# Two layers of cross-attention with gated and quantised feed-forward steps

A Trainium2 kernel in raw Bass, and a series of changes to it. Each change is traced through the code, then its result is given.

The first block builds keys and values for both layers: context rows land in `cx`, the PE transposes them into PSUM, and ScalarE and VectorE split them into fp16 high and low parts (`c0h`, `c0l`, `c1`). Six of the eight key and value weight items are split the same way by `kv_high` and `kv_low`, the last two by Pool. For each of `NG` groups the PE makes `KVT` tiles into a ring of `RING` = 4 PSUM banks; ScalarE takes each tile's high part, VectorE its low part, and the sync engine stores them to DRAM. The first group's context arrives in two halves through `turn_half` and `split_half`, the later groups through DMA transposes. A second block runs attention and feed-forward per batch; explicit semaphore counts order all engines.

## The inputs

The reference program's inputs, by name, type and shape:

~~~text
x: float32 [32, 256, 256]
ctx_768: float32 [32, 77, 192]
L0_xattn_Wq: float32 [256, 1024]
L0_xattn_Wk: float32 [192, 1024]
L0_xattn_Wv: float32 [192, 1024]
L0_xattn_Wo: float32 [1024, 256]
L0_xattn_bo: float32 [256]
L0_ffn_w_gate: int32 [768, 256]
L0_ffn_w_up: int32 [768, 256]
L0_ffn_w_down: int32 [256, 768]
L1_xattn_Wq: float32 [256, 1024]
L1_xattn_Wk: float32 [192, 1024]
L1_xattn_Wv: float32 [192, 1024]
L1_xattn_Wo: float32 [1024, 256]
L1_xattn_bo: float32 [256]
L1_ffn_rhs: float32 [256, 256]
~~~

## The kernel

This version passes the check below. Parts that the changes do not touch are left out, as marked.

~~~python
from contextlib import ExitStack
import numpy as np
import concourse.bass as bass
from concourse import mybir
ALU = mybir.AluOpType
ACT = mybir.ActivationFunctionType
F32 = mybir.dt.float32
F32R = mybir.dt.float32r
F16 = mybir.dt.float16
I32 = mybir.dt.int32
AX_X = mybir.AxisListType.X
P = 128
HEADS, DH = 16, 64
UNITS = 4
HPU = HEADS // UNITS
PPU = HPU // 2
EPS = 1e-5
INT8_MAX = 127.0
MAGIC = 1.5 * 2.0 ** 23
def xattn_ffn_kernel(nc, x, ctx, wq0, wk0, wv0, wo0, bo0, w_gate, w_up, w_down,
                     wq1, wk1, wv1, wo1, bo1, rhs, out):
    B, NQ, D = x.shape
    NK, DC = ctx.shape[1], ctx.shape[2]
    INNER = HEADS * DH
    HID = w_gate.shape[0]
    QT = NQ // P
    KT = D // P
    MT = INNER // P
    HC = HID // P
    HALF = MT // 2
    DCR = DC - P
    TOK = B * NK
    HB = 4
    HG = HB * NK
    GRP = 2 * HG
    NG = TOK // GRP
    SUB = [(0, P), (P, P), (2 * P, HG - 2 * P)]
    VR = (GRP + P - 1) // P
    SUBV = [(t * P, min(P, GRP - t * P)) for t in range(VR)]
    assert NG * GRP == TOK and DCR == 64 and KT == 2 and QT == 2 and HC == 6
    NB = 2 * B
    G_SCALE = 0.5 / INT8_MAX
    W_UP = 64.0
    Q_DOWN, O_DOWN = DH ** -0.5 / W_UP, 1.0 / W_UP
    H_UP = 0.5
    HID_SCALE = 0.5 * H_UP / INT8_MAX ** 2
    FFN_SCALE = 1.0 / (H_UP * INT8_MAX)
    stack = ExitStack()
    with stack:
        def sb(name, shape, dt, where=stack):
            return where.enter_context(nc.sbuf_tensor(name, shape, dt))
        def sem(name):
            return stack.enter_context(nc.semaphore(name))
        keys_d = [nc.dram_tensor(f"keys_{l}", (P, B, 2, 2, HALF, NK), F16).ap() for l in range(2)]
        vals_d = [nc.dram_tensor(f"vals_{l}", (2, TOK, INNER), F16).ap() for l in range(2)]
        mid_d = nc.dram_tensor("mid_x", (B, NQ, D), F32).ap()
        nrm_d = nc.dram_tensor("mid_n", (B, NQ, D), F32).ap()
# ... lines 58 to 77 left out
        psum = stack.enter_context(nc.psum_tensor("psum", [P, 8, 512], F32))
# ... lines 79 to 85 left out
        SC = psum[:, 0:2, 0:HPU * NK]
        OV = psum[:, 4, :].rearrange("p (a q) -> p a q", q=NQ)
        OA = psum[:, 5, :].rearrange("p (t d) -> p t d", d=D)
        RG = [psum[:, i, :].rearrange("p (a q) -> p a q", q=NQ) for i in (6, 7, 2, 3)]
        FIRST = psum[:, 0, :].rearrange("p (a q) -> p a q", q=NQ)
# ... lines 91 to 99 left out
        r_sp = x_pair[:, 1, 0:P]
        kf_h = [[sb(f"w{k}{i}_h{l}", [P, INNER], F16, early) for l in range(2)] for k in "kv" for i in range(2)]
        kf_l = [[sb(f"w{k}{i}_l{l}", [P, INNER], F16, early) for l in range(2)] for k in "kv" for i in range(2)]
        cx_all = sb("cx", [P, 2 * 3 * 2 * P], F32, early)
        cx = [cx_all[:, i * 6 * P:(i + 1) * 6 * P].rearrange("p (t c) -> p t c", t=3) for i in range(2)]
        cg = cx_all[:, 0:VR * DC].rearrange("p (t c) -> p t c", t=VR)
        cx16 = sb("cx16", [P, 3, VR, P], F16, early)
        ct = [sb(f"ct{i}", [P, 3, VR * P], F16, early) for i in range(2)]
        c0h, c0l, c1 = ([ct[i][:, k, :] for i in range(2)] for k in range(3))
        c1t = sb("c1t", [P, HG], F16, early)
        qo_land = sb("qo_land", [P, 2, INNER], F32, early)
        int_land = sb("int_land", [P, 6, HID], I32, early)
# ... lines 112 to 115 left out
        s_k = [sem(f"s_k{j}") for j in range(8)]
        s_kh = sem("s_kh")
        s_kl = sem("s_kl")
        s_kp = sem("s_kp")
        s_ri = [sem(f"s_ri{i}") for i in range(6)]
# ... lines 121 to 130 left out
        kv_items = []
        for l, (wk, wv) in enumerate(((wk0, wv0), (wk1, wv1))):
            for k, w in ((0, wk), (2, wv)):
                kv_items.append(([(w[0:P, :], 0, P)], kf_h[k][l][:, :], kf_l[k][l][:, :], P))
                kv_items.append(([(w[P:DC, :], 0, DCR), (w[P:DC, :], DCR, DCR)],
                                 kf_h[k + 1][l][:, :], kf_l[k + 1][l][:, :], P))
        kv_raw = 2 * [raw[:, 0, :], raw[:, 1, :], raw_f2[:, 0:INNER], x_pair[:, :, :].rearrange("p i c -> p (i c)")]
        qo_items = []
        for l, (wq, wo) in enumerate(((wq0, wo0), (wq1, wo1))):
            for k in range(2):
                qo_items.append((wq[k * P:(k + 1) * P, :], wq_h[l][:, k, :], wq_l[l][:, k, :], W_UP))
# ... lines 142 to 147 left out
                src = w[a * 3 * P:(a + 1) * 3 * P, :].rearrange("(t p) d -> p t d", p=P)
                turned.append((src, [wT[:, k, a * 3 * P:(a + 1) * 3 * P].rearrange("p (t q) -> p t q", q=P)
                                     for k in range(KT)]))
        for a in range(KT):
            turned.append((w_down[a * P:(a + 1) * P, :], [wdT[:, :, a * P:(a + 1) * P]]))
        NQO, NT = len(qo_items), len(turned)
        qo_raw = 2 * [qo_land[:, 0, :], qo_land[:, 1, :], raw[:, 0, :], raw[:, 1, :]]
        s_cx = [sem(f"s_cx{i}") for i in range(2)]
        s_ct = sem("s_ct")
        s_cxd = sem("s_cxd")
        s_cg, s_cgh, s_cgl, s_ctd = sem("s_cg"), sem("s_cgh"), sem("s_cgl"), sem("s_ctd")
        s_wd = [sem(f"s_wd{j}") for j in range(6)]
        s_ch = sem("s_ch")
        s_cl = sem("s_cl")
        s_kv = sem("s_kv")
        s_kvh = sem("s_kvh")
        s_kvf = sem("s_kvf")
        s_sk = [sem(f"s_sk{i}") for i in range(2)]
        s_sv = [sem(f"s_sv{t}") for t in range(VR)]
        HALVES = INNER // 512
        KVL = 2 * MT + VR * HALVES
        KVT = 2 * KVL
        RING = 4
        assert KVT % RING == 0
        def kv_tiles():
            for l in range(2):
                for half in range(2):
                    for m in range(MT):
                        yield l, "k", m, half
                for t in range(VR):
                    for hf in range(HALVES):
                        yield l, "v", t, hf
        def kv_bank(j, kind, a):
            if kind == "k":
                return psum[:, 2 + j % RING, 0:HG]
            return psum[0:SUBV[a][1], 2 + j % RING, 0:512]
        def kv_source(j, kind, a):
            o = kv_bank(j, kind, a)
            return o.rearrange("p (b k) -> p b k", k=NK) if kind == "k" else o
        def kv_place(part, kind, a, b):
            if kind == "k":
                return ks[b][:, :, a // HALF, part, a % HALF, :]
            return vs[0:SUBV[a][1], part, a, b * 512:(b + 1) * 512]
        def after(eng, s, count):
            if not (isinstance(count, int) and count <= 0):
                eng.wait_ge(s, count)
# ... lines 194 to 204 left out
        def home(b):
            return 1 if b in (1, 3) else 0
        def turned_rows(b, part):
            return xT[home(b)][:, :, part, :, :]
        def batch_of(ap, b):
            return ap[bass.ds(b, 1)].rearrange("o p t d -> (o p) t d")
        def load_keys(sp, g, b, l):
            for a in range(2):
                rows = slice(a * DH, (a + 1) * DH)
                sp.dma_start(kb[g][rows, a].rearrange("p r m k -> p (r m k)"),
                             keys_d[l][rows, b, g].rearrange("p r m k -> p (r m k)")).then_inc(s_kb[g], 16)
        def turn_rows(sp, b, like):
            sp.wait_ge(s_x16l, b)
# ... lines 218 to 235 left out
        def queries(pe, u, l, b, o, halved):
            for a in range(PPU):
                w = slice((u * PPU + a) * P, (u * PPU + a + 1) * P)
                oo = o[:, a, :].rearrange("p (t q) -> p t q", q=P)
                terms = [(ww, part, k) for k in range(KT) for ww, part in
                         ((wq_h[l], 0), (wq_h[l], 1), (wq_l[l], 0))]
                for q, (ww, part, k) in enumerate(terms):
                    last = product(pe, oo, ww[:, k, w], xT[home(b)][:, :, part, k, :], halved, start=(q == 0),
                                   stop=(q == len(terms) - 1))
            last.then_inc(s_q, 1)
        def high(act, dst, src, scale=1.0):
            return act.activation(dst, src, ACT.Copy, scale=scale)
        def normalise(act, dst, src, rs, k, s_done):
            for t in range(QT):
                act.activation(dst[:, t, :], src[:, t, :], ACT.Identity, scale=rs[:, t:t + 1],
                               bias=nmr[k][:, t:t + 1]).then_inc(s_done, 1)
        def cast_rows(act, b):
            act.wait_ge(s_xn, QT * (b + 1))
            after(act, s_xd, 16 * (b - 1))
            high(act, x16[:, :, 0, :], xn).then_inc(s_x16h, 1)
        def low(dve, dst, src, hi):
            return dve.tensor_tensor(dst, src, hi, ALU.subtract)
        def low_q(dve, i, src):
            return dve.scalar_tensor_tensor(out=qT_l[i][:, :, :], in0=src, scalar=Q_DOWN, in1=qT_h[i][:, :, :],
                                            op0=ALU.mult, op1=ALU.subtract)
        def spreads(dve, src, st, s_done):
            for t in range(QT):
                dve.bn_stats(st[:, t, :], src[:, t, :]).then_inc(s_done, 1)
# ... lines 264 to 270 left out
        def shift(dve, k, mv, rs, count):
            dve.wait_ge(s_inv[k], count)
            dve.scalar_tensor_tensor(out=nmr[k][:, :], in0=mv[:, :, 0], scalar=-1.0, in1=rs[:, :],
                                     op0=ALU.mult, op1=ALU.mult).then_inc(s_nmr[k], 1)
        def low_rows(dve, b):
            dve.wait_ge(s_x16h, b)
            low(dve, x16[:, :, 1, :], xn, x16[:, :, 0, :]).then_inc(s_x16l, 1)
        def inverse(pool, k, ve, rs, count):
            pool.wait_ge(s_var[k], count)
            pool.tensor_tensor(rs[:, :], ve[:, :], half_neg[:, :], ALU.pow).then_inc(s_inv[k], 1)
        CONVERT_AT = {(1, 16): 0, (1, 20): 1, (1, 42): 2, (1, 46): 3, (2, 16): 4, (2, 20): 5}
        QO_AT = {(0, 43): 0, (0, 47): 1, (1, 6): 2, (1, 24): 3, (1, 50): 4, (2, 6): 5, (2, 24): 6, (3, 43): 7}
        QO_LOW_AT = {(i, j + 1): k for (i, j), k in QO_AT.items()}
        WEIGHT_AT = {5: 2, 9: 3, 17: 4, 20: 5}
        WEIGHTS_AFTER = {(1, 0, 2): 0, (1, 0, 3): 1, (1, 1, 4): 2, (2, 0, 0): 3, (2, 0, 3): 5}
        SPLIT_AT = {29: 0, 33: 1}
        with nc.Block() as block:
            @block.sync
            def _(sp):
                def load_half(n):
                    for (t0, rows), t in zip(SUB, range(3)):
                        src = ctx_t[n * HG + t0:n * HG + t0 + rows, :]
                        sp.dma_start(cx[n][0:rows, t, 0:DC], src).then_inc(s_cx[n], 16)
                def load_group(g):
                    t1 = (VR - 1) * P
                    src = ctx_t[g * GRP:(g + 1) * GRP, :]
                    sp.dma_start(cg[:, 0:VR - 1, :], src[0:t1, :].rearrange("(t p) c -> p t c", p=P)).then_inc(s_cg, 16)
                    sp.dma_start(cg[0:GRP - t1, VR - 1, :], src[t1:GRP, :]).then_inc(s_cg, 16)
                def turn_group(g):
                    sp.wait_ge(s_cgl, 2 * g)
                    after(sp, s_kv, (g - 1) * KVT)
                    sp.dma_start_transpose(ct[g % 2][:, :, :].rearrange("p r (t q) -> p (r t) q", q=P),
                                           cx16[:, :, :, :].rearrange("p r t c -> p (r t c)")).then_inc(s_ctd, 16)
                def turn_weights(j):
                    sp.wait_ge(s_int, j + 1)
                    dsts = turned[j][1]
                    n = HID // len(dsts)
                    for k, dst in enumerate(dsts):
                        sp.dma_start_transpose(dst, w16[j % 4][:, k * n:(k + 1) * n]).then_inc(s_wd[j], 16)
                def load_item(j):
                    for src, p0, n in kv_items[j][0]:
                        sp.dma_start(kv_raw[j][p0:p0 + n, :], src).then_inc(s_k[j], 16)
                load_half(0)
                load_item(0)
                load_item(1)
                load_half(1)
                for j in range(2, 4):
                    load_item(j)
                for j in range(4, 8):
                    sp.wait_ge(s_kl, j - 3)
                    load_item(j)
                    if j == 5:
                        sp.wait_ge(s_ct, 4)
                        load_group(1)
                for l, bo in enumerate((bo0, bo1)):
                    src = bo.rearrange("(o d) -> o d", o=1).to_broadcast([P, D])
                    sp.dma_start(bo_b[l][:, :], src).then_inc(s_bo, 16)
                def store_keys(i, l, half):
                    sp.wait_ge(s_kvf, RING + i * KVT + l * KVL + (half + 1) * MT)
                    b0 = (2 * i + half) * HB
                    sp.dma_start(keys_d[l][:, b0:b0 + HB].rearrange("p b g r m k -> p (b g r m k)"),
                                 ks[half][:, :, :, :, :, :].rearrange("p b g r m k -> p (b g r m k)")).then_inc(
                                     s_sk[half], 16)
                def store_values(i, l, t):
                    t0, rows = SUBV[t]
                    sp.wait_ge(s_kvf, RING + i * KVT + l * KVL + 2 * MT + (t + 1) * HALVES)
                    for part in range(2):
                        sp.dma_start(vals_d[l][part, i * GRP + t0:i * GRP + t0 + rows, :],
                                     vs[0:rows, part, t, :]).then_inc(s_sv[t], 16)
                for i in range(NG - 1):
                    if 1 <= i:
# ... lines 342 to 354 left out
                def load_rows(b):
                    sp.dma_start(x_in, batch_of(x_src[0], b)).then_inc(s_x, 16)
# ... lines 357 to 377 left out
                    store_values(i, 1, t)
            @block.gpsimd
            def _(pool):
                for t, value in ((ident, 0.0), (ident16, 0.0), (half_neg, -0.5), (eps, EPS)):
                    pool.memset(t[:, :], value).then_inc(s_z, 1)
                pool.wait_ge(s_z, 4)
                for t in (ident, ident16):
                    pool.affine_select(out=t[:, :], in_=t[:, :], compare_op=ALU.not_equal, fill=1.0, base=0,
                                       pattern=[[-1, P]], channel_multiplier=1).then_inc(s_z, 1)
                for n in range(2):
                    pool.wait_ge(s_cx[n], 48)
                    for rows, ts in ((P, slice(0, 2)), (SUB[2][1], slice(2, 3))):
                        pool.tensor_copy(cx[n][0:rows, ts, DC:2 * P], cx[n][0:rows, ts, P:DC]).then_inc(s_cxd, 1)
                for done, j in ((0, 6), (3, 7)):
                    _, hi, lo, rows = kv_items[j]
                    pool.wait_ge(s_k[j], 16 * len(kv_items[j][0]))
                    pool.tensor_scalar(kv_raw[j], kv_raw[j], W_UP, None, ALU.mult).then_inc(s_kp, 1)
                    pool.wait_ge(s_kp, done + 1)
                    pool.tensor_copy(hi, kv_raw[j]).then_inc(s_kp, 1)
                    pool.wait_ge(s_kp, done + 2)
                    pool.tensor_tensor(lo, kv_raw[j][0:rows, :], hi[0:rows, :], ALU.subtract).then_inc(s_kp, 1)
                for t in kb:
                    pool.memset(t[:, :, :, :, :], 0.0).then_inc(s_kz, 1)
                for t in p16:
                    pool.memset(t[:, :, :, :, :], 0.0).then_inc(s_kz, 1)
                def load_ints(j):
                    d, src = int_land[:, j, :], turned[j][0]
                    if len(src.shape) == 3:
                        d = d.rearrange("p (t d) -> p t d", d=D)
                    pool.dma_start(d, src).then_inc(s_ri[j], 16)
                def load_qo(k):
                    if k >= 4:
                        pool.wait_ge(s_wl, k - 3)
                    elif k >= 2:
                        pool.wait_ge(s_kl, k + 3)
                    d, src = qo_raw[k], qo_items[k][0]
                    if len(src.shape) == 3:
                        d = d.rearrange("p (t d) -> p t d", d=D)
                    pool.dma_start(d, src).then_inc(s_ro[k], 16)
                def paced(j):
                    pool.wait_ge(s_kvf, RING + j)
                load_qo(0)
                load_qo(1)
                paced(KVL + 6)
                load_qo(2)
                load_qo(3)
                for j in range(NT):
                    paced(KVL + 12 + 5 * j)
                    load_ints(j)
                for k in range(4, 8):
                    load_qo(k)
                pool.dma_start(rhs_raw[:, :].rearrange("p (t d) -> p t d", d=D),
                               rhs.rearrange("(t p) d -> p t d", p=P)).then_inc(s_rr, 16)
                pool.wait_ge(s_mv, QT)
                pool.tensor_tensor(ve1[:, :], mv1[:, :, 1], eps[:, :], ALU.add).then_inc(s_ve, 1)
                pool.wait_ge(s_ve, 1)
                pool.tensor_tensor(rs1[:, :], ve1[:, :], half_neg[:, :], ALU.pow).then_inc(s_rs, 1)
                inverse(pool, 0, ve1, rs1, 1)
            @block.scalar
            def _(act):
                def kv_high(j):
                    act.wait_ge(s_k[j], 16 * len(kv_items[j][0]))
                    act.activation(kv_items[j][1], kv_raw[j], ACT.Copy, scale=W_UP).then_inc(s_kh, 1)
                def split_half(n):
                    at, par = slice(n % 2 * HG, (n % 2 + 1) * HG), n // 2 % 2
                    act.wait_ge(s_ct, 2 * n + 1)
                    act.activation(c0h[par][:, at], psum[:, 0, 0:HG], ACT.Copy).then_inc(s_ch, 1)
                    act.wait_ge(s_ct, 2 * n + 2)
                    after(act, s_cl, 2 * n)
                    act.activation(c1t[DCR:P, :], psum[DCR:P, 1, 0:HG], ACT.Copy).then_inc(s_ch, 1)
                    act.activation(c1[par][0:DCR, at], psum[0:DCR, 1, 0:HG], ACT.Copy).then_inc(s_ch, 1)
                def split_group(g, part):
                    if part == 0:
                        act.wait_ge(s_cg, 32 * g)
                        after(act, s_ctd, 16 * (g - 1))
                        act.activation(cx16[:, 0, :, :], cg[:, :, 0:P], ACT.Copy).then_inc(s_cgh, 1)
                    else:
                        act.activation(cx16[:, 2, :, 0:DCR], cg[:, :, P:DC], ACT.Copy).then_inc(s_cgh, 1)
                def high_tile(i, j, l, kind, a, b):
                    if kind == "k" and a == 0:
                        after(act, s_sk[b], 16 * (2 * i + l))
                    if kind == "v" and b == 0:
                        after(act, s_sv[a], 32 * (2 * i + l))
                    act.wait_ge(s_kv, i * KVT + j + 1)
                    act.activation(kv_place(0, kind, a, b), kv_source(j, kind, a), ACT.Copy,
                                   scale=O_DOWN).then_inc(s_kvh, 1)
                split_half(0)
                kv_high(0)
                kv_high(1)
                def qo_high(k):
                    _, hi, lo, scale = qo_items[k]
                    act.wait_ge(s_ro[k], 16)
                    act.activation(hi, qo_raw[k], ACT.Copy, scale=scale).then_inc(s_wh, 1)
                for i in range(NG):
                    for j, tile in enumerate(kv_tiles()):
                        high_tile(i, j, *tile)
                        if i == 0 and j == 3:
                            split_half(1)
                        if i == 0 and j in WEIGHT_AT:
                            kv_high(WEIGHT_AT[j])
                        if i < NG - 1 and j in SPLIT_AT:
                            split_group(i + 1, SPLIT_AT[j])
                        if (i, j) in QO_AT:
                            qo_high(QO_AT[i, j])
                        if (i, j) == (NG - 1, 21):
                            act.wait_ge(s_xt, 1)
                            high(act, turned_rows(0, 0),
                                 FIRST.rearrange("p k (t q) -> p t k q", q=P)).then_inc(s_xh, 1)
                        if (i, j) == (NG - 1, 28):
                            act.wait_ge(s_q, 1)
                            high(act, qT_h[0][:, :, :], RG[0], Q_DOWN).then_inc(s_qh, 1)
                        if (i, j) == (NG - 1, 35):
                            act.wait_ge(s_nmr[0], 1)
                            normalise(act, xn, x_in, rs1, 0, s_xn)
                            cast_rows(act, 1)
            @block.vector
            def _(dve):
                def kv_low(j):
                    _, hi, lo, rows = kv_items[j]
                    dve.wait_ge(s_kh, j + 1)
                    dve.scalar_tensor_tensor(out=lo, in0=kv_raw[j][0:rows, :], scalar=W_UP, in1=hi[0:rows, :],
                                             op0=ALU.mult, op1=ALU.subtract).then_inc(s_kl, 1)
                def split_half(n):
                    at, par = slice(n % 2 * HG, (n % 2 + 1) * HG), n // 2 % 2
                    dve.wait_ge(s_ch, 3 * n + 1)
                    dve.tensor_tensor(c0l[par][:, at], psum[:, 0, 0:HG], c0h[par][:, at],
                                      ALU.subtract).then_inc(s_cl, 1)
                    dve.wait_ge(s_ch, 3 * n + 3)
                    dve.tensor_tensor(c1[par][DCR:P, at], psum[DCR:P, 1, 0:HG], c1t[DCR:P, :],
                                      ALU.subtract).then_inc(s_cl, 1)
                def split_group(g, part):
                    dve.wait_ge(s_cgh, 2 * (g - 1) + part + 1)
                    if part == 0:
                        low(dve, cx16[:, 1, :, :], cg[:, :, 0:P], cx16[:, 0, :, :]).then_inc(s_cgl, 1)
                    else:
                        low(dve, cx16[:, 2, :, DCR:P], cg[:, :, P:DC], cx16[:, 2, :, 0:DCR]).then_inc(s_cgl, 1)
                def low_tile(i, j, l, kind, a, b):
                    dve.wait_ge(s_kvh, i * KVT + j + 1)
                    dve.scalar_tensor_tensor(out=kv_place(1, kind, a, b), in0=kv_source(j, kind, a), scalar=O_DOWN,
                                             in1=kv_place(0, kind, a, b), op0=ALU.mult,
                                             op1=ALU.subtract).then_inc(s_kvf, 1)
                split_half(0)
                kv_low(0)
                kv_low(1)
                def convert(j):
                    dve.wait_ge(s_ri[j], 16)
                    if j < 4:
                        dve.wait_ge(s_kp, 3)
                    else:
                        dve.wait_ge(s_wd[j - 4], 16 * len(turned[j - 4][1]))
                    o, i = w16[j % 4], int_land[:, j, :]
                    if len(turned[j][1]) == KT:
                        o = o.rearrange("p (k t q) -> p k t q", k=KT, q=P)
                        i = i.rearrange("p (t k q) -> p k t q", k=KT, q=P)
                        for k in range(KT):
                            last = dve.tensor_copy(o[:, k], i[:, k])
                    else:
                        last = dve.tensor_copy(o, i)
                    last.then_inc(s_int, 1)
# ... lines 537 to 563 left out
                    else:
                        dve.wait_ge(s_rt, 3)
                    dve.tensor_scalar(r_sp, ident[:, :], 0.0, r_scale[:, t:t + 1], ALU.mult, ALU.add).then_inc(s_rq, 1)
                def place_rhs():
                    dve.wait_ge(s_rt, 2)
                    dve.tensor_copy(rhs_q[:, :, :], psum[:, 1, :].rearrange("p (t d) -> p t d", d=D)).then_inc(s_rq, 1)
                for i in range(NG):
                    for j, tile in enumerate(kv_tiles()):
                        low_tile(i, j, *tile)
                        if i == 0 and j == 3:
                            split_half(1)
                        if i == 0 and j in WEIGHT_AT:
                            kv_low(WEIGHT_AT[j])
                        if i < NG - 1 and j in SPLIT_AT:
                            split_group(i + 1, SPLIT_AT[j])
                        if (i, j) in CONVERT_AT:
                            convert(CONVERT_AT[i, j])
                        if (i, j) in QO_LOW_AT:
                            qo_low(QO_LOW_AT[i, j])
# ... lines 583 to 614 left out
                            spreads(dve, x_in, st1, s_st)
                            moments(dve, 0, st1, mv1, ve1, s_st, s_mv, 1)
                        if (i, j) == (3, 33):
                            shift(dve, 0, mv1, rs1, 1)
                        if (i, j) == (3, 37):
                            low_rows(dve, 1)
            @block.tensor
            def _(pe):
                def turn_half(n):
                    pe.wait_ge(s_cx[n], 48)
                    pe.wait_ge(s_cxd, 2 * (n + 1))
                    after(pe, s_cl, 2 * n)
                    for k in range(2):
                        for (t0, rows), t in zip(SUB, range(3)):
                            last = pe.transpose(psum[:, k, t0:t0 + rows], cx[n % 2][0:rows, t, k * P:(k + 1) * P],
                                                ident[0:rows, 0:rows])
                        last.then_inc(s_ct, 1)
                def first_tiles():
                    h0, l0, h1 = c0h[0][:, 0:HG], c0l[0][:, 0:HG], c1[0][:, 0:HG]
                    for q, (w, r, s_need, need) in enumerate((
                            (kf_h[0][0], h0, s_kh, 1), (kf_h[0][0], l0, s_cl, 1), (kf_l[0][0], h0, s_kl, 1),
                            (kf_h[1][0], h1, s_kh, 2), (kf_l[1][0], h1, s_kl, 2))):
                        pe.wait_ge(s_need, need)
                        if q == 0:
                            pe.wait_ge(s_ch, 1)
                        if q == 3:
                            pe.wait_ge(s_ch, 3)
                            pe.wait_ge(s_cl, 2)
                        for j in range(RING):
                            last = pe.matmul(kv_bank(j, "k", j), w[:, j * P:(j + 1) * P], r, start=(q == 0),
                                             stop=(q == 4))
                            if q == 4:
                                last.then_inc(s_kv, 1)
                def tile_product(i, j, l, kind, a, b):
                    par = i % 2
                    if l == 0:
                        pe.wait_ge(s_kl, 2 if kind == "k" else 4)
                    else:
                        pe.wait_ge(*((s_kl, 6) if kind == "k" else (s_kp, 6)))
                    if l == 0 and kind == "k" and a == 0:
                        if i == 0:
                            pe.wait_ge(s_cl, 2 * b + 2)
                        elif b == 0:
                            pe.wait_ge(s_ctd, 16 * i)
                    pe.wait_ge(s_kvf, i * KVT + j + 1)
                    o = kv_bank(j, kind, a)
                    h0, l0, h1 = c0h[par], c0l[par], c1[par]
                    if kind == "k":
                        w, ts = slice(a * P, (a + 1) * P), slice(b * HG, (b + 1) * HG)
                        terms = [(kf_h[0][l][:, w], h0[:, ts]), (kf_h[0][l][:, w], l0[:, ts]),
                                 (kf_l[0][l][:, w], h0[:, ts]), (kf_h[1][l][:, w], h1[:, ts]),
                                 (kf_l[1][l][:, w], h1[:, ts])]
                    else:
                        w = slice(b * 512, (b + 1) * 512)
                        ts = slice(SUBV[a][0], SUBV[a][0] + SUBV[a][1])
                        terms = [(h0[:, ts], kf_h[2][l][:, w]), (l0[:, ts], kf_h[2][l][:, w]),
                                 (h0[:, ts], kf_l[2][l][:, w]), (h1[:, ts], kf_h[3][l][:, w]),
                                 (h1[:, ts], kf_l[3][l][:, w])]
                    for q, (lhsT, r) in enumerate(terms):
                        last = pe.matmul(o, lhsT, r, start=(q == 0), stop=(q == len(terms) - 1))
                    last.then_inc(s_kv, 1)
                def turn_rhs():
                    pe.wait_ge(s_rr, 16)
                    pe.wait_ge(s_cl, 4)
                    for t in range(KT):
                        for k in range(KT):
# ... lines 681 to 689 left out
                    last.then_inc(s_rt, 1)
                def turn_scales(t, steps):
                    pe.wait_ge(s_rq, steps)
                    pe.transpose(psum[:, 0, t * P:(t + 1) * P], r_sp, ident[:, :]).then_inc(s_rt, 1)
                pe.sem_inc(s_kvf, RING)
                pe.wait_ge(s_z, 6)
                turn_half(0)
                for i in range(NG):
                    for j, tile in enumerate(kv_tiles()):
                        if i == 0 and j == 0:
                            first_tiles()
                        if i > 0 or j >= RING:
                            tile_product(i, j, *tile)
                        if i == 0 and j == 3:
                            turn_half(1)
                        if (i, j) == (2, 42):
                            turn_rhs()
                        if (i, j) == (2, 49):
                            turn_back()
                            turn_scales(0, 8)
                        if (i, j) == (3, 0):
                            turn_scales(1, 9)
# ... lines 712 to 737 left out
        x2 = sb("x2", [P, QT, D], F32)
        x216 = sb("x216", [P, QT, 2, D], F16)
        x2T = sb("x2T", [P, QT, 2, KT, P], F16)
        th = sb("th", [P, 2, NQ], F32)
        sg = sb("sg", [P, 2, NQ], F32)
        hf = sb("hf", [P, 2, NQ], F32)
        hT_h = sb("hT_h", [P, HC, NQ], F16)
        hT_l = sb("hT_l", [P, HC, NQ], F16)
        am = sb("am", [P, QT], F32)
        lsc = sb("lsc", [P, QT], F32)
        linv = sb("linv", [P, QT], F32)
        q_a = sb("q_a", [P, QT, D], F32)
        q_i = sb("q_i", [P, QT, D], F16)
        qiT = sb("qiT", [P, KT, NQ], F16)
        ya = sb("ya", [P, QT, D], F32)
        y = sb("y", [P, QT, D], F32)
        yo = sb("yo", [P, QT, D], F32)
        s_vb = [sem(f"s_vb{g}") for g in range(2)]
        s_xr, s_xb, s_x1 = sem("s_xr"), sem("s_xb"), sem("s_x1")
# ... lines 757 to 773 left out
        def as_f16(bank):
            return bank[:, 0, :].bitcast(F16).rearrange("p (k q) -> p k q", q=NQ)
        FAR = range(-3, 4)
        def layers(h):
            return {d: (h + d) // B if 0 <= h + d < NB else None for d in FAR}
        LOW_DVE = (1, 4)
        LOW_POOL = tuple(c for c in range(HC) if c not in LOW_DVE)
# ... lines 781 to 834 left out
        LOOPS = ((4, B - 4), (B + 4, NB - 4))
# ... lines 836 to 849 left out
        with nc.Block() as block:
            @block.sync
            def _(sp):
# ... lines 853 to 869 left out
                sp.sem_inc(s_ys, 16)
                t0, rows = SUBV[VR - 1]
                for part in range(2):
                    sp.dma_start(vals_d[1][part, (NG - 1) * GRP + t0:(NG - 1) * GRP + t0 + rows, :],
                                 vs[0:rows, part, VR - 1, :]).then_inc(s_sv[VR - 1], 16)
                for half in range(2):
                    sp.wait_ge(s_sk[half], 16 * 2 * NG)
# ... lines 877 to 945 left out
            def _(pe):
                def scores(k, u, t, k_need, halved):
# ... lines 948 to 952 left out
                    for a in range(PPU):
                        o = SC[:, t, a * 2 * NK:(a + 1) * 2 * NK].rearrange("p (a k) -> p a k", k=NK)
                        ts = slice(t * P, (t + 1) * P)
                        for q, (w, part) in enumerate(((qT_h[i], 0), (qT_h[i], 1), (qT_l[i], 0))):
                            last = product(pe, o, w[:, a, ts], kb[u // 2][:, :, part, u % 2 * PPU + a, :], halved,
                                           start=(q == 0), stop=(q == 2))
                    last.then_inc(s_s, 1)
                def project(k, u, l):
                    pe.wait_ge(s_ol, k + 1)
                    for t in range(QT):
                        for a in range(PPU):
                            ts, m = slice(t * P, (t + 1) * P), u * PPU + a
                            for q, (oo, ww) in enumerate(((oT_h[u % 2], wo_h[l]), (oT_l[u % 2], wo_h[l]),
                                                          (oT_h[u % 2], wo_l[l]))):
                                first = u == 0 and t == 0 and a == 0 and q == 0
                                last = product(pe, OA[:, t, :], oo[:, a, ts], ww[:, m, :], l == 0 or u != 1,
                                               start=first, stop=(u == UNITS - 1 and a == PPU - 1 and q == 2),
                                               skip_group_check=True)
                    if u == UNITS - 1:
                        last.then_inc(s_oa, 1)
                def weigh_values(k, u, v_need, p_need):
# ... lines 974 to 976 left out
                    for a in range(PPU):
                        for q, (part, pp) in enumerate(((0, 0), (0, 1), (1, 0))):
                            for b in range(2):
                                hd = 2 * a + b
# ... lines 981 to 984 left out
                def gate_up(c, o):
                    for a, w in ((0, wgT), (1, wuT)):
                        oo = o[:, a, :].rearrange("p (t q) -> p t q", q=P)
                        terms = [(k, part) for k in range(KT) for part in range(2)]
                        for q, (k, part) in enumerate(terms):
                            last = product(pe, oo, w[:, k, c * P:(c + 1) * P], x2T[:, :, part, k, :], True,
                                           start=(q == 0), stop=(q == len(terms) - 1))
                    last.then_inc(s_g, 1)
                def down(t, o):
                    terms = [(c, hh) for c in range(HC) for hh in (hT_h, hT_l)]
                    for q, (c, hh) in enumerate(terms):
                        last = product(pe, o[:, 0, :], hh[:, c, t * P:(t + 1) * P], wdT[:, c, :], True, start=(q == 0),
                                       stop=(q == len(terms) - 1))
# ... lines 998 to 1005 left out
                    def bank(*use):
                        where, before = plan[use]
                        if before is not None:
                            pe.wait_ge(*released(before[0], h + before[1]))
                        return RG[where]
# ... lines 1011 to 1065 left out
                    def bank(*use):
                        return RG[plan[use][0]]
# ... lines 1068 to 1155 left out
                    def bank(*use):
                        return RG[plan[use][0]]
# ... lines 1158 to 1171 left out
                    def low_hidden(c, b):
                        dve.wait_ge(s_hh, HC * b + c + 1)
                        low(dve, hT_l[:, c, :], hf[:, c % 2, :], hT_h[:, c, :]).then_inc(s_hld, 1)
# ... lines 1175 to 1189 left out
                    def reciprocals(k, i, t):
                        dve.wait_ge(s_e, QT * k + t + 1)
                        dve.reciprocal(rden[i][:, t, :], den[i][:, t, :]).then_inc(s_r, 1)
# ... lines 1193 to 1307 left out
            def _(pool):
                def body(h, like, lay, plan):
                    def low_hidden(c, b):
                        pool.wait_ge(s_hh, HC * b + c + 1)
                        pool.tensor_tensor(hT_l[:, c, :], hf[:, c % 2, :], hT_h[:, c, :],
                                           ALU.subtract).then_inc(s_hlp, 1)
                    def probabilities(b, v, t, between=None):
                        k = UNITS * b + v
                        i = v % 2
                        d = p16[i]
                        pool.wait_ge(s_r, QT * k + t + 1)
                        after(pool, s_pl, QT * (k - 1) + t + 1)
                        r = rden[i][:, t, :].unsqueeze(2).to_broadcast([P, HPU, NK])
                        pool.tensor_tensor(pr[:, t, :, :], ex[i][:, t, :, :], r, ALU.mult).then_inc(s_p, 1)
                        pool.wait_ge(s_p, QT * k + t + 1)
                        after(pool, s_pt[(v - 2) % UNITS], 32 * (b + v // 2))
                        pool.tensor_copy(d[:, t, 0, :, 0:NK], pr[:, t, :, :]).then_inc(s_ph, 1)
                        if between is not None:
                            low_hidden(*between)
                        pool.wait_ge(s_ph, QT * k + t + 1)
                        pool.tensor_tensor(d[:, t, 1, :, 0:NK], pr[:, t, :, :], d[:, t, 0, :, 0:NK],
                                           ALU.subtract).then_inc(s_pl, 1)
                    for u in range(UNITS):
                        if u == 0 and lay[-3] == 0:
                            low_hidden(2, h - 3)
                        if u == 2 and lay[-1] == 0:
                            pool.wait_ge(s_xr, 16 * h)
                            bias = bo_b[lay[-1]][:, :].unsqueeze(1).to_broadcast([P, QT, D])
                            pool.tensor_tensor(x_res[:, :, :], x_res[:, :, :], bias, ALU.add).then_inc(s_xb, 1)
                        if lay[(u - 1) // UNITS] is not None:
                            probabilities(h + (u - 1) // UNITS, (u - 1) % UNITS, 1,
                                          (5, h - 3) if u == 1 and lay[-3] == 0 else None)
                        elif u == 1 and lay[-3] == 0:
                            low_hidden(5, h - 3)
                        if u == 0 and lay[-3] == 0:
                            low_hidden(3, h - 3)
                        if u == 3 and lay[-2] == 0:
                            after(pool, s_y, 16 * (h - 1))
                            after(pool, s_yn, QT * (h - 2))
                            pool.wait_ge(s_x1, h - 1)
                            pool.tensor_copy(y[:, :, :], x1[:, :, :]).then_inc(s_yx, 1)
                        if u == 3 and lay[-1] == 1:
                            inverse(pool, 1, ve2, rs2, h)
                        if u == 1 and lay[2] == 0:
                            inverse(pool, 0, ve1, rs1, h + 2)
                        if lay[0] is not None:
                            probabilities(h, u, 0)
                        if u == 2 and lay[-3] == 0:
                            inverse(pool, 2, ve3, rs3, h - 2)
                        if u == 2 and lay[-2] == 0:
                            low_hidden(0, h - 2)
                        if u == 3 and lay[-1] == 0:
                            inverse(pool, 1, ve2, rs2, h)
                for h in range(NB + 2):
                    body(h, h, *kinds[h])
_INS = ['x', 'ctx_768', 'L0_xattn_Wq', 'L0_xattn_Wk', 'L0_xattn_Wv', 'L0_xattn_Wo', 'L0_xattn_bo',
        'L0_ffn_w_gate', 'L0_ffn_w_up', 'L0_ffn_w_down', 'L1_xattn_Wq', 'L1_xattn_Wk', 'L1_xattn_Wv',
        'L1_xattn_Wo', 'L1_xattn_bo', 'L1_ffn_rhs']
_OUTS = [((32, 256, 256), 'float32')]
def kernel(**inputs):
# ... lines 1368 to 1373 left out
    for name in _INS:
        a = _np.ascontiguousarray(inputs[name])
        arrays[f"in_{name}_dram"] = a
        args.append(nc.dram_tensor(f"in_{name}_dram", a.shape, _mybir.dt.from_np(a.dtype), kind="ExternalInput").ap())
    for i, (shape, dtype) in enumerate(_OUTS):
        dt = _mybir.dt.from_np(_np.dtype(dtype))
        args.append(nc.dram_tensor(f"out_{i}_dram", shape, dt, kind="ExternalOutput").ap())
# ... lines 1381 to 1384 left out
~~~

## The check

Each version is built for the chip and then run in the instruction-level simulator with its race detector on. The run must end, and the outputs must be finite and agree with the reference within bounds. A version can fail by a data race (a PSUM bank conflict among them), a semaphore race, a deadlock, NaN or inf, wrong values, a read of memory that it has not written, or a refusal by the build. The simulator fills memory that was never written with NaN and refuses most reads of bytes that still belong to an earlier tile.

## Change 1, to the kernel above

~~~diff
--- before.py
+++ after.py
@@ -154,7 +154,6 @@
         qo_raw = 2 * [qo_land[:, 0, :], qo_land[:, 1, :], raw[:, 0, :], raw[:, 1, :]]
         s_cx = [sem(f"s_cx{i}") for i in range(2)]
         s_ct = sem("s_ct")
-        s_cxd = sem("s_cxd")
         s_cg, s_cgh, s_cgl, s_ctd = sem("s_cg"), sem("s_cgh"), sem("s_cgl"), sem("s_ctd")
         s_wd = [sem(f"s_wd{j}") for j in range(6)]
         s_ch = sem("s_ch")
@@ -281,7 +280,7 @@
         CONVERT_AT = {(1, 16): 0, (1, 20): 1, (1, 42): 2, (1, 46): 3, (2, 16): 4, (2, 20): 5}
         QO_AT = {(0, 43): 0, (0, 47): 1, (1, 6): 2, (1, 24): 3, (1, 50): 4, (2, 6): 5, (2, 24): 6, (3, 43): 7}
         QO_LOW_AT = {(i, j + 1): k for (i, j), k in QO_AT.items()}
-        WEIGHT_AT = {5: 2, 9: 3, 17: 4, 20: 5}
+        WEIGHT_AT = {3: 2, 7: 3, 17: 4, 20: 5}
         WEIGHTS_AFTER = {(1, 0, 2): 0, (1, 0, 3): 1, (1, 1, 4): 2, (2, 0, 0): 3, (2, 0, 3): 5}
         SPLIT_AT = {29: 0, 33: 1}
         with nc.Block() as block:
@@ -290,7 +289,8 @@
                 def load_half(n):
                     for (t0, rows), t in zip(SUB, range(3)):
                         src = ctx_t[n * HG + t0:n * HG + t0 + rows, :]
-                        sp.dma_start(cx[n][0:rows, t, 0:DC], src).then_inc(s_cx[n], 16)
+                        sp.dma_start(cx[n % 2][0:rows, t, 0:DC], src).then_inc(s_cx[n % 2], 16)
+                        sp.dma_start(cx[n % 2][0:rows, t, DC:2 * P], src[:, P:DC]).then_inc(s_cx[n % 2], 16)
                 def load_group(g):
                     t1 = (VR - 1) * P
                     src = ctx_t[g * GRP:(g + 1) * GRP, :]
@@ -310,9 +310,9 @@
                 def load_item(j):
                     for src, p0, n in kv_items[j][0]:
                         sp.dma_start(kv_raw[j][p0:p0 + n, :], src).then_inc(s_k[j], 16)
-                load_half(0)
                 load_item(0)
                 load_item(1)
+                load_half(0)
                 load_half(1)
                 for j in range(2, 4):
                     load_item(j)
@@ -384,10 +384,6 @@
                 for t in (ident, ident16):
                     pool.affine_select(out=t[:, :], in_=t[:, :], compare_op=ALU.not_equal, fill=1.0, base=0,
                                        pattern=[[-1, P]], channel_multiplier=1).then_inc(s_z, 1)
-                for n in range(2):
-                    pool.wait_ge(s_cx[n], 48)
-                    for rows, ts in ((P, slice(0, 2)), (SUB[2][1], slice(2, 3))):
-                        pool.tensor_copy(cx[n][0:rows, ts, DC:2 * P], cx[n][0:rows, ts, P:DC]).then_inc(s_cxd, 1)
                 for done, j in ((0, 6), (3, 7)):
                     _, hi, lo, rows = kv_items[j]
                     pool.wait_ge(s_k[j], 16 * len(kv_items[j][0]))
@@ -461,9 +457,9 @@
                     act.wait_ge(s_kv, i * KVT + j + 1)
                     act.activation(kv_place(0, kind, a, b), kv_source(j, kind, a), ACT.Copy,
                                    scale=O_DOWN).then_inc(s_kvh, 1)
-                split_half(0)
                 kv_high(0)
                 kv_high(1)
+                split_half(0)
                 def qo_high(k):
                     _, hi, lo, scale = qo_items[k]
                     act.wait_ge(s_ro[k], 16)
@@ -471,7 +467,7 @@
                 for i in range(NG):
                     for j, tile in enumerate(kv_tiles()):
                         high_tile(i, j, *tile)
-                        if i == 0 and j == 3:
+                        if i == 0 and j == 1:
                             split_half(1)
                         if i == 0 and j in WEIGHT_AT:
                             kv_high(WEIGHT_AT[j])
@@ -516,9 +512,9 @@
                     dve.scalar_tensor_tensor(out=kv_place(1, kind, a, b), in0=kv_source(j, kind, a), scalar=O_DOWN,
                                              in1=kv_place(0, kind, a, b), op0=ALU.mult,
                                              op1=ALU.subtract).then_inc(s_kvf, 1)
-                split_half(0)
                 kv_low(0)
                 kv_low(1)
+                split_half(0)
                 def convert(j):
                     dve.wait_ge(s_ri[j], 16)
                     if j < 4:
@@ -570,7 +566,7 @@
                 for i in range(NG):
                     for j, tile in enumerate(kv_tiles()):
                         low_tile(i, j, *tile)
-                        if i == 0 and j == 3:
+                        if i == 0 and j == 1:
                             split_half(1)
                         if i == 0 and j in WEIGHT_AT:
                             kv_low(WEIGHT_AT[j])
@@ -621,8 +617,7 @@
             @block.tensor
             def _(pe):
                 def turn_half(n):
-                    pe.wait_ge(s_cx[n], 48)
-                    pe.wait_ge(s_cxd, 2 * (n + 1))
+                    pe.wait_ge(s_cx[n % 2], 96 * (n // 2 + 1))
                     after(pe, s_cl, 2 * n)
                     for k in range(2):
                         for (t0, rows), t in zip(SUB, range(3)):
@@ -744,6 +739,7 @@
         hT_h = sb("hT_h", [P, HC, NQ], F16)
         hT_l = sb("hT_l", [P, HC, NQ], F16)
         am = sb("am", [P, QT], F32)
+        am_n, step_n = sb("am_n", [P, QT], F32), sb("step_n", [P, QT], F32)
         lsc = sb("lsc", [P, QT], F32)
         linv = sb("linv", [P, QT], F32)
         q_a = sb("q_a", [P, QT, D], F32)
~~~

The change fills columns `DC:2 * P` of `cx` by extra DMAs instead of Pool copies, drops `s_cxd`, loads weight items ahead of the context halves, and moves `split_half` calls and `WEIGHT_AT` entries. Two things are to be checked: whether `s_cx` at 96 covers every DMA into the half that `turn_half` reads, and whether the new orders of `split_half`, `kv_high` and `kv_low` leave no circular wait with `first_tiles`.

`load_half(n)` starts two DMAs for each of the three tiles of `SUB`: one writes columns `0:DC`, the other `DC:2 * P`, 64 columns taken from `src[:, P:DC]`. All six add 16 to `s_cx[n % 2]`, and each half is loaded once, so 96 is the final count. `turn_half` waits for `96 * (n // 2 + 1)`, which is 96 for n = 0 and 1. The wait passes only with all six landed, and no Pool copy writes there any more.

ScalarE's `kv_high(0)` and `kv_high(1)` need only DMAs that SP starts without a wait; its `split_half(0)` needs `s_ct` at 2 from `turn_half(0)`. VectorE's two `kv_low` calls need `s_kh` at 2, its `split_half(0)` needs `s_ch` at 3. These calls give all that `first_tiles` asks for: `s_kh` 2, `s_ch` 3, `s_cl` 2, `s_kl` 2.

`first_tiles` raises `s_kv` to 4 without a wait on `s_kvf`. The PE then enters `turn_half(1)` with `s_cl` at 2 and raises `s_ct` to 4, so both `split_half(1)` calls after tile 1 proceed. Items 2 and 3, now split after tiles 3 and 7, come from DMAs that SP starts without a wait, and both are split ahead of the value tiles, which ask for `s_kl` at 4.

Verdict: it passes the check.

Result: the version passed the check.

## Change 2, on top of change 1

~~~diff
--- before.py
+++ after.py
@@ -624,22 +624,6 @@
                             last = pe.transpose(psum[:, k, t0:t0 + rows], cx[n % 2][0:rows, t, k * P:(k + 1) * P],
                                                 ident[0:rows, 0:rows])
                         last.then_inc(s_ct, 1)
-                def first_tiles():
-                    h0, l0, h1 = c0h[0][:, 0:HG], c0l[0][:, 0:HG], c1[0][:, 0:HG]
-                    for q, (w, r, s_need, need) in enumerate((
-                            (kf_h[0][0], h0, s_kh, 1), (kf_h[0][0], l0, s_cl, 1), (kf_l[0][0], h0, s_kl, 1),
-                            (kf_h[1][0], h1, s_kh, 2), (kf_l[1][0], h1, s_kl, 2))):
-                        pe.wait_ge(s_need, need)
-                        if q == 0:
-                            pe.wait_ge(s_ch, 1)
-                        if q == 3:
-                            pe.wait_ge(s_ch, 3)
-                            pe.wait_ge(s_cl, 2)
-                        for j in range(RING):
-                            last = pe.matmul(kv_bank(j, "k", j), w[:, j * P:(j + 1) * P], r, start=(q == 0),
-                                             stop=(q == 4))
-                            if q == 4:
-                                last.then_inc(s_kv, 1)
                 def tile_product(i, j, l, kind, a, b):
                     par = i % 2
                     if l == 0:
@@ -691,10 +675,7 @@
                 turn_half(0)
                 for i in range(NG):
                     for j, tile in enumerate(kv_tiles()):
-                        if i == 0 and j == 0:
-                            first_tiles()
-                        if i > 0 or j >= RING:
-                            tile_product(i, j, *tile)
+                        tile_product(i, j, *tile)
                         if i == 0 and j == 3:
                             turn_half(1)
                         if (i, j) == (2, 42):
@@ -739,7 +720,6 @@
         hT_h = sb("hT_h", [P, HC, NQ], F16)
         hT_l = sb("hT_l", [P, HC, NQ], F16)
         am = sb("am", [P, QT], F32)
-        am_n, step_n = sb("am_n", [P, QT], F32), sb("step_n", [P, QT], F32)
         lsc = sb("lsc", [P, QT], F32)
         linv = sb("linv", [P, QT], F32)
         q_a = sb("q_a", [P, QT, D], F32)
~~~

The change deletes `first_tiles`, so that `tile_product` also makes the first `RING` key tiles one by one, and drops the buffers `am_n` and `step_n`. Two things are to be checked: whether the waits on `s_kl` and `s_cl` in `tile_product` cover everything that `s_kh` and `s_ch` guarded, and whether the PE reaches `turn_half(1)` without needing work queued behind `split_half(1)` on the other engines.

`tile_product(0, 0, ...)` waits for `s_kl` at 2 and, since `a == 0` and `i == 0`, for `s_cl` at `2 * b + 2` = 2. `s_kl` reaches 2 through `kv_low(0)` and `kv_low(1)`, and `kv_low(1)` waits for `s_kh` at 2, so both high weight parts are written too. `s_cl` reaches 2 through the two subtractions of VectorE's `split_half(0)`; the second waits for `s_ch` at 3, which counts the three ScalarE writes `c0h`, `c1t` and `c1`. Every operand of the five terms is therefore complete, and tiles 1 to 3 follow tile 0 in the PE's program with operands from the same buffers.

For tiles 0 to 3 the wait on `s_kvf` asks for 1 to 4, and `pe.sem_inc(s_kvf, RING)` has already given 4. The PE needs nothing from either tile loop before `turn_half(1)`, which asks for `s_cx[1]` at 96 and `s_cl` at 2. ScalarE's `split_half(1)` follows tile 1, which needs `s_kv` at 2, and then `s_ct` at 3 and 4 arrives. Only tile 4 asks for `s_kvf` at 5, and VectorE's tile 0 supplies it.

Verdict: it passes the check.

Result: the version passed the check.

## Change 3, on top of change 2

~~~diff
--- before.py
+++ after.py
@@ -467,7 +467,7 @@
                 for i in range(NG):
                     for j, tile in enumerate(kv_tiles()):
                         high_tile(i, j, *tile)
-                        if i == 0 and j == 1:
+                        if i == 0 and j == 3:
                             split_half(1)
                         if i == 0 and j in WEIGHT_AT:
                             kv_high(WEIGHT_AT[j])
@@ -512,9 +512,9 @@
                     dve.scalar_tensor_tensor(out=kv_place(1, kind, a, b), in0=kv_source(j, kind, a), scalar=O_DOWN,
                                              in1=kv_place(0, kind, a, b), op0=ALU.mult,
                                              op1=ALU.subtract).then_inc(s_kvf, 1)
+                split_half(0)
                 kv_low(0)
                 kv_low(1)
-                split_half(0)
                 def convert(j):
                     dve.wait_ge(s_ri[j], 16)
                     if j < 4:
~~~

The change moves ScalarE's `split_half(1)` from after tile 1 to after tile 3, and puts VectorE's `split_half(0)` ahead of `kv_low(0)` and `kv_low(1)`. Two things are to be checked: whether ScalarE can reach `split_half(1)` while VectorE waits on `s_ch` after tile 1, and whether VectorE's wait in `split_half(0)` is met without any `s_kl` increment queued behind it.

VectorE still calls `split_half(1)` after tile 1 and waits there for `s_ch` at 4. ScalarE now passes tiles 2 and 3 before its own `split_half(1)`; `high_tile` for them asks for `s_kv` at 3 and 4, and its other waits do not apply, since `a` is not 0 there. The PE makes tiles 2 and 3 with `s_kvf` at 3 and 4, which `pe.sem_inc(s_kvf, RING)` gave at the start, so no VectorE tile is needed. `turn_half(1)` follows with `s_cl` at 2 and raises `s_ct` to 4. ScalarE's `split_half(1)` then raises `s_ch` from 3 to 6, and VectorE goes on.

VectorE's `split_half(0)` waits for `s_ch` at 1 and 3. ScalarE supplies them after `kv_high(0)` and `kv_high(1)`, which need only `s_k[0]` and `s_k[1]`, and after `s_ct` at 2. The PE asks for `s_z` before `turn_half(0)`, which asks for `s_cx[0]`. SP issues those loads ahead of its first wait on `s_kl`. None of these steps needs `kv_low`. Tile 0 still waits for both `s_kl` at 2 and `s_cl` at 2.

Verdict: it passes the check.

Result: the version passed the check.

## Change 4, to the kernel above

~~~diff
--- before.py
+++ after.py
@@ -386,8 +386,7 @@
                                        pattern=[[-1, P]], channel_multiplier=1).then_inc(s_z, 1)
                 for n in range(2):
                     pool.wait_ge(s_cx[n], 48)
-                    for rows, ts in ((P, slice(0, 2)), (SUB[2][1], slice(2, 3))):
-                        pool.tensor_copy(cx[n][0:rows, ts, DC:2 * P], cx[n][0:rows, ts, P:DC]).then_inc(s_cxd, 1)
+                    pool.tensor_copy(cx[n][:, :, DC:2 * P], cx[n][:, :, P:DC]).then_inc(s_cxd, 1)
                 for done, j in ((0, 6), (3, 7)):
                     _, hi, lo, rows = kv_items[j]
                     pool.wait_ge(s_k[j], 16 * len(kv_items[j][0]))
@@ -622,7 +621,7 @@
             def _(pe):
                 def turn_half(n):
                     pe.wait_ge(s_cx[n], 48)
-                    pe.wait_ge(s_cxd, 2 * (n + 1))
+                    pe.wait_ge(s_cxd, n + 1)
                     after(pe, s_cl, 2 * n)
                     for k in range(2):
                         for (t0, rows), t in zip(SUB, range(3)):
~~~

The change replaces the two Pool copies per context half by one copy over all partitions and all three tiles of `cx[n]`, and lowers the `s_cxd` wait to `n + 1`. Two things are to be checked: whether `s_cxd` at `n + 1` means that the copy for half `n` is complete, and whether every element of `cx[n]` that the copy reads has been written.

The loop on Pool now issues one `tensor_copy` per half, with one increment of `s_cxd`, so the counts are 1 for `cx[0]` and 2 for `cx[1]`. The Trainium skill's GPSIMD page states that each core finishes its share of an instruction before it starts the next, and that completion needs all eight cores. `pe.wait_ge(s_cxd, n + 1)` therefore means that the copy of half `n` is complete.

The writers of `cx[n]` ahead of that copy are the three DMAs of `load_half`, into `cx[n][0:rows, t, 0:DC]`. `rows` comes from `SUB`: 128, 128 and `HG - 2 * P`. The third tile is short, as the old loop's `SUB[2][1]` rows for it show, so its partitions from `SUB[2][1]` up to 127 receive nothing. The new copy reads `cx[n][:, :, P:DC]`, all 128 partitions of all three tiles, and so includes them. Already at n = 0 Pool reads part of `cx` that was never written.

On a chip the stray values would do no harm, since `turn_half` reads only `cx[n % 2][0:rows, t, ...]`. The rule of the check on unwritten memory is broken all the same.

Verdict: it reads memory that it has not written, or goes out of bounds.

Result: the version read memory that it had not written, or went out of bounds.

~~~text
RuntimeError: Attempt to read data for sbuf tensor cx (id: 65) accessed memory that's partially uninitialized
~~~

## Change 5, on top of change 2

~~~diff
--- before.py
+++ after.py
@@ -154,6 +154,7 @@
         qo_raw = 2 * [qo_land[:, 0, :], qo_land[:, 1, :], raw[:, 0, :], raw[:, 1, :]]
         s_cx = [sem(f"s_cx{i}") for i in range(2)]
         s_ct = sem("s_ct")
+        s_cxd = sem("s_cxd")
         s_cg, s_cgh, s_cgl, s_ctd = sem("s_cg"), sem("s_cgh"), sem("s_cgl"), sem("s_ctd")
         s_wd = [sem(f"s_wd{j}") for j in range(6)]
         s_ch = sem("s_ch")
@@ -280,7 +281,7 @@
         CONVERT_AT = {(1, 16): 0, (1, 20): 1, (1, 42): 2, (1, 46): 3, (2, 16): 4, (2, 20): 5}
         QO_AT = {(0, 43): 0, (0, 47): 1, (1, 6): 2, (1, 24): 3, (1, 50): 4, (2, 6): 5, (2, 24): 6, (3, 43): 7}
         QO_LOW_AT = {(i, j + 1): k for (i, j), k in QO_AT.items()}
-        WEIGHT_AT = {3: 2, 7: 3, 17: 4, 20: 5}
+        WEIGHT_AT = {5: 2, 9: 3, 17: 4, 20: 5}
         WEIGHTS_AFTER = {(1, 0, 2): 0, (1, 0, 3): 1, (1, 1, 4): 2, (2, 0, 0): 3, (2, 0, 3): 5}
         SPLIT_AT = {29: 0, 33: 1}
         with nc.Block() as block:
@@ -289,8 +290,7 @@
                 def load_half(n):
                     for (t0, rows), t in zip(SUB, range(3)):
                         src = ctx_t[n * HG + t0:n * HG + t0 + rows, :]
-                        sp.dma_start(cx[n % 2][0:rows, t, 0:DC], src).then_inc(s_cx[n % 2], 16)
-                        sp.dma_start(cx[n % 2][0:rows, t, DC:2 * P], src[:, P:DC]).then_inc(s_cx[n % 2], 16)
+                        sp.dma_start(cx[n][0:rows, t, 0:DC], src).then_inc(s_cx[n], 16)
                 def load_group(g):
                     t1 = (VR - 1) * P
                     src = ctx_t[g * GRP:(g + 1) * GRP, :]
@@ -310,9 +310,9 @@
                 def load_item(j):
                     for src, p0, n in kv_items[j][0]:
                         sp.dma_start(kv_raw[j][p0:p0 + n, :], src).then_inc(s_k[j], 16)
+                load_half(0)
                 load_item(0)
                 load_item(1)
-                load_half(0)
                 load_half(1)
                 for j in range(2, 4):
                     load_item(j)
@@ -384,6 +384,10 @@
                 for t in (ident, ident16):
                     pool.affine_select(out=t[:, :], in_=t[:, :], compare_op=ALU.not_equal, fill=1.0, base=0,
                                        pattern=[[-1, P]], channel_multiplier=1).then_inc(s_z, 1)
+                for n in range(2):
+                    pool.wait_ge(s_cx[n], 48)
+                    for rows, ts in ((P, slice(0, 2)), (SUB[2][1], slice(2, 3))):
+                        pool.tensor_copy(cx[n][0:rows, ts, DC:2 * P], cx[n][0:rows, ts, P:DC]).then_inc(s_cxd, 1)
                 for done, j in ((0, 6), (3, 7)):
                     _, hi, lo, rows = kv_items[j]
                     pool.wait_ge(s_k[j], 16 * len(kv_items[j][0]))
@@ -457,9 +461,9 @@
                     act.wait_ge(s_kv, i * KVT + j + 1)
                     act.activation(kv_place(0, kind, a, b), kv_source(j, kind, a), ACT.Copy,
                                    scale=O_DOWN).then_inc(s_kvh, 1)
+                split_half(0)
                 kv_high(0)
                 kv_high(1)
-                split_half(0)
                 def qo_high(k):
                     _, hi, lo, scale = qo_items[k]
                     act.wait_ge(s_ro[k], 16)
@@ -467,7 +471,7 @@
                 for i in range(NG):
                     for j, tile in enumerate(kv_tiles()):
                         high_tile(i, j, *tile)
-                        if i == 0 and j == 1:
+                        if i == 0 and j == 3:
                             split_half(1)
                         if i == 0 and j in WEIGHT_AT:
                             kv_high(WEIGHT_AT[j])
@@ -512,9 +516,9 @@
                     dve.scalar_tensor_tensor(out=kv_place(1, kind, a, b), in0=kv_source(j, kind, a), scalar=O_DOWN,
                                              in1=kv_place(0, kind, a, b), op0=ALU.mult,
                                              op1=ALU.subtract).then_inc(s_kvf, 1)
+                split_half(0)
                 kv_low(0)
                 kv_low(1)
-                split_half(0)
                 def convert(j):
                     dve.wait_ge(s_ri[j], 16)
                     if j < 4:
@@ -566,7 +570,7 @@
                 for i in range(NG):
                     for j, tile in enumerate(kv_tiles()):
                         low_tile(i, j, *tile)
-                        if i == 0 and j == 1:
+                        if i == 0 and j == 3:
                             split_half(1)
                         if i == 0 and j in WEIGHT_AT:
                             kv_low(WEIGHT_AT[j])
@@ -617,7 +621,8 @@
             @block.tensor
             def _(pe):
                 def turn_half(n):
-                    pe.wait_ge(s_cx[n % 2], 96 * (n // 2 + 1))
+                    pe.wait_ge(s_cx[n], 48)
+                    pe.wait_ge(s_cxd, 2 * (n + 1))
                     after(pe, s_cl, 2 * n)
                     for k in range(2):
                         for (t0, rows), t in zip(SUB, range(3)):
~~~

The change brings back the Pool copies into `cx` with `s_cxd`, the earlier load order, `split_half` positions and `WEIGHT_AT` entries, while `tile_product` still makes every tile. Two things are to be checked: whether the `s_kl` and `s_cl` waits in `tile_product` cover the operands of the first `RING` tiles, and whether `split_half(1)` after tile 3 on ScalarE and VectorE leaves no circular wait with `turn_half(1)`.

`tile_product(0, 0, ...)` waits for `s_kl` at 2 and `s_cl` at 2. `kv_low(1)` waits for `s_kh` at 2, so `s_kl` at 2 covers high and low weights alike. The second subtraction of VectorE's `split_half(0)` waits for `s_ch` at 3, so `s_cl` at 2 covers `c0h`, `c0l` and both parts of `c1`. ScalarE and VectorE run `split_half(0)` first; it needs `turn_half(0)`, whose waits are `s_cx[0]` at 48, three DMAs of 16, and `s_cxd` at 2, two Pool copies. None of them depends on a weight.

Tiles 0 to 3 ask for `s_kvf` at 1 to 4, which `pe.sem_inc(s_kvf, RING)` supplied. The PE so reaches `turn_half(1)`, which asks for `s_cx[1]` at 48, `s_cxd` at 4 and `s_cl` at 2. Pool's four copies wait for DMAs alone. ScalarE passes tiles 0 to 3 on `s_kv` 1 to 4 and VectorE on `s_kvh`; both then find `s_ct` at 4 and `s_ch` at 6 coming. Tile 4 needs `s_kvf` at 5 from VectorE's tile 0, and tile 8, the first with `b` = 1, waits for `s_cl` at 4.

Verdict: it passes the check.

Result: the version passed the check.

## Change 6, to the kernel above

~~~diff
--- before.py
+++ after.py
@@ -622,7 +622,7 @@
             def _(pe):
                 def turn_half(n):
                     pe.wait_ge(s_cx[n], 48)
-                    pe.wait_ge(s_cxd, 2 * (n + 1))
+                    pe.wait_ge(s_cxd, n + 1)
                     after(pe, s_cl, 2 * n)
                     for k in range(2):
                         for (t0, rows), t in zip(SUB, range(3)):
~~~

The change lowers the count of `s_cxd` that `turn_half` waits for from `2 * (n + 1)` to `n + 1`. Two things are to be checked: whether `s_cxd` at 1 means that all columns `DC:2 * P` of `cx[0]` read by `turn_half(0)` are written, and whether `s_cxd` at 2 means the same of `cx[1]` for `turn_half(1)`.

For each half Pool issues two copies, and each adds 1 to `s_cxd`. The first covers tiles `slice(0, 2)`, the second tile `slice(2, 3)` with `SUB[2][1]` rows. So 1 stands for tiles 0 and 1 of `cx[0]`, 2 for the whole of `cx[0]`, 3 and 4 for `cx[1]`. `turn_half(0)` now waits for 1. Its pass with `k` = 1 reads `cx[0][0:rows, t, P:2 * P]` for all three tiles, and half of these columns, `DC:2 * P`, come from Pool. For `t` = 2 that write is the second copy, which the count of 1 leaves out. `s_cx[0]` at 48 covers only the DMAs into `0:DC`. No other line orders the PE behind that copy, so the last transpose of `k` = 1 races with it.

`turn_half(1)` waits for 2, which both copies of `cx[0]` already give. Neither copy of `cx[1]` is covered, and its pass with `k` = 1 has the same fault on all three tiles. The PE runs `turn_half(0)` ahead of all tiles and `turn_half(1)` after tile 3, so the race on `cx[0]` is met first.

Verdict: it fails with a data race.

Result: the version failed with a data race.

~~~text
RaceCondition: Single-core race (core 0)
READ(cx) without proper synchronization with prior op WRITE(cx) which is Pool instruction #13, but this READ is only synchronized with Pool instructions through #12.
Prior Instruction I-287 :  PL TensorCopy out=[dt.float32@cx_set+704:[[1536, 52], [1, 64]]] in=[dt.float32@cx_set+640:[[1536, 52], [1, 64]]]  update:S[s_cxd]++1
Current Instruction I-1414 :  PE Matmult out=[dt.float32@psum_set+768:[[4096, 128], [1, 52]]] in=[dt.float32@ident_set:[[128, 52], [1, 52]], dt.float32@cx_set+640:[[1536, 52], [1, 128]]] start_tensor_calc=True stop_tensor_calc=True is_transpose=True tile_size=(64, 128) tile_position=(0, 0)  update:S[s_ct]++1
~~~
